# A change to a kernel

A Trainium2 kernel in raw Bass. Each change is traced through the code before it is run; then its result is given, and at the end why.

## The inputs

From the reference program:

~~~python
kernel_name = 'mk_cond_resid_d4_seqx_r2_0bb943'
~~~

The reference program's inputs, by name, type and shape:

~~~text
x: float32 [8, 512, 512]
fside_BxSxS_0: float32 [8, 512, 512]
itok_B_18_1004: int32 [8]
itok_B_0_5: int32 [8]
itok_B_0_8: int32 [8]
itok_B_0_3: int32 [8]
L0_cond_Wq: float32 [512, 512]
L0_cond_bq: float32 [512]
L0_cond_Wk: float32 [512, 512]
L0_cond_bk: float32 [512]
L0_cond_Wv: float32 [512, 512]
L0_cond_bv: float32 [512]
L0_cond_Wo: float32 [512, 512]
L0_cond_bo: float32 [512]
L0_cond_b_prev: float32 [1, 1, 512]
L0_cond_b_self: float32 [1, 1, 512]
L1_cond_braak_embed: float32 [6, 512]
L2_cond_W1: float32 [10, 512, 128]
L2_cond_b1: float32 [10, 128]
L2_cond_W2: float32 [10, 128, 512]
L2_cond_b2: float32 [10, 512]
L2_cond_gamma: float32 [10, 512]
L2_cond_beta: float32 [10, 512]
L3_cond_lora_A: float32 [4, 16, 512]
L3_cond_lora_B: float32 [4, 512, 16]
L3_cond_lang_embed: float32 [4, 512]
~~~

## The kernel

This version passes the check below. Parts that the changes do not touch are left out, as marked.

~~~python
from contextlib import ExitStack
import concourse.bass as bass
from concourse import mybir
F32 = mybir.dt.float32
F16 = mybir.dt.float16
I32 = mybir.dt.int32
ALU = mybir.AluOpType
ACT = mybir.ActivationFunctionType
AX_X = mybir.AxisListType.X
B, S, D = 8, 512, 512
H, DH = 16, 32
P = 128
NT = S // P
ND = D // P
NG, NJ = H // 4, 4
# ... lines 16 to 18 left out
EPS = 1e-5
# ... lines 20 to 25 left out
LOW_ROW = 32
NROWS = LOW_ROW + H
# ... lines 28 to 55 stand in the diff
        if maxima:
# ... lines 57 to 66 stand in the diff
        uses[bank].append(step)
    n = m = 0
    for step in order_mid(False, True):
        if step[0] == "MROW":
            give(2, step)
        elif step[0] in ("IN", "Q", "K", "KS", "VS", "V", "SROW"):
# ... lines 73 to 77 left out
    for g in range(NG):
        give(3, ("SELF", g))
    for g in range(NG):
# ... lines 81 to 83 left out
        for k in range(NT):
            give(4, ("ST", g, k, 0))
# ... lines 86 to 92 stand in the diff
        if step[0] in ring:
            give(ring[step[0]][step[1] % 2], step)
    for step in order_mid(True, False):
        if step[0] != "NORM":
            give(2, step)
# ... lines 98 to 103 stand in the diff
    with ctx:
        def sb(name, shape, dt=F32):
            return ctx.enter_context(nc.sbuf_tensor(name, shape, dt))
        def sem(name):
            return ctx.enter_context(nc.semaphore(name))
        ident = sb("ident", [P, P])
        w_hi = sb("w_hi", [P, 4, ND, D], F16)
        w_lo = sb("w_lo", [P, 4, ND, D], F16)
# ... lines 112 to 119 left out
        tiles_in = sb("tiles_in", [P, NT, D])
        xT = sb("xT", [P, 2, ND, S], F16)
        fT = sb("fT", [P, 2, ND, S], F16)
# ... lines 123 to 127 left out
        V = sb("V", [P, NT, D])
# ... lines 129 to 137 left out
        x1 = sb("x1", [P, NT, D])
# ... lines 139 to 147 left out
        st = sb("st", [P, 2, 8])
# ... lines 149 to 153 left out
        gr = sb("gr", [P, D])
        br = sb("br", [P, D])
# ... lines 156 to 172 left out
        mask16 = half[0:B, 0, 0, :]
        mask_dram = nc.dram_tensor("mask_rows", (B, S), F16, kind="Internal").ap()
        lone = {k: ctx.enter_context(nc.psum_tensor(f"bank{k}", [P, 512], F32)) for k in range(4)}
        pair = {k: ctx.enter_context(nc.psum_tensor(f"banks{k}", [P, 2, 512], F32)) for k in (4, 6)}
        full = {k: sem(f"full{k}") for k in USES}
        free = {k: sem(f"free{k}") for k in USES}
        def bank(step):
            k = WHERE[step][0]
# ... lines 181 to 193 stand in the diff
            return free[WHERE[step][0]]
        vec_in = sem("vec_in")
# ... lines 196 to 210 left out
        tile_in = [sem(f"tile_in{n}") for n in range(NT)]
        in_hi = sem("in_hi")
        qk_hi = sem("qk_hi")
        qk_lo = sem("qk_lo")
# ... lines 215 to 240 left out
        xb_done = sem("xb_done")
        xg_done = sem("xg_done")
        mean_done = sem("mean_done")
        sq_done = sem("sq_done")
        newton = sem("newton")
# ... lines 246 to 253 stand in the diff
                wait_full(eng, ("PV", g), i)
            else:
# ... lines 256 to 258 left out
        def hi_lo(eng, out_ap, left, right, close, fresh=True):
# ... lines 260 to 267 left out
        def _(eng):
# ... lines 269 to 272 left out
            eng.affine_select(out=ident[:, :], in_=ident[:, :], compare_op=ALU.not_equal, fill=1.0,
                              base=0, pattern=[[-1, P]], channel_multiplier=1).then_inc(sel_ready, 1)
            for n, low in enumerate((0, LOW_ROW)):
                for g in range(NG):
                    v = head_rows32[:, g, :].rearrange("h (j d) -> h j d", j=NJ)
                    eng.wait_ge(sel_ready, 1 + NG * n + g)
                    eng.affine_select(out=v, in_=v, compare_op=ALU.not_equal, fill=1.0 / RS, base=-g - low,
                                      pattern=[[-NG, NJ], [0, DH]], channel_multiplier=1).then_inc(sel_ready, 1)
            eng.wait_ge(sel_ready, 1 + 2 * NG)
            eng.iota(kpos, pattern=[[1, S]], base=0, channel_multiplier=0,
                     allow_small_or_imprecise_dtypes=True).then_inc(sel_ready, 1)
            def mid(tail, head, i):
                b = i + 1 if tail else i
# ... lines 286 to 292 stand in the diff
                    elif step[0] == "X2T":
                        t = step[1]
                        if t >= 2:
                            wait_read(eng, ("ADP", t - 2), i)
                        else:
                            wait_used(eng, NSTEP - 1, i)
                        if t == 0:
                            eng.wait_ge(par_in, i * 96 + 96)
# ... lines 301 to 316 stand in the diff
                    eng.tensor_tensor(x1[:, t, :], x1[:, t, :], bo_rows[:, :], ALU.add).then_inc(x_bo, 1)
            eng.wait_ge(vec_in, 6 * 16)
            mid(False, True, 0)
# ... lines 320 to 327 stand in the diff
        def _(eng):
            for n, (v, r) in enumerate(((bq, bq), (bk, bk), (bv, bv), (b_self, b_self), (b_prev, b_prev))):
                flat = v if len(v.shape) == 1 else v.rearrange("a c n -> (a c n)")
                eng.dma_start(vecs[4 * n:4 * n + 4, :], flat.rearrange("(t p) -> t p", p=P)).then_inc(vec_in, 16)
            eng.dma_start(bo_rows[:, :], bo.rearrange("(a n) -> a n", a=1).to_broadcast([P, D])).then_inc(vec_in, 16)
            eng.dma_start(idx[:, 0:B], stage_.rearrange("(a n) -> a n", a=1)).then_inc(idx_in, 16)
            eng.dma_start(idx[:, B:2 * B], lang_.rearrange("(a n) -> a n", a=1)).then_inc(idx_in, 16)
            eng.dma_start(idx[:, 2 * B:3 * B], rlang_.rearrange("(a n) -> a n", a=1)).then_inc(idx_in, 16)
# ... lines 336 to 345 left out
            def load_tile(n, b):
                src = x if n < NT else f
                t = n % NT
                if isinstance(b, int):
                    rows = src[b, t * P:(t + 1) * P, :]
                else:
                    rows = src[bass.ds(b, 1), t * P:(t + 1) * P, :].rearrange("a p n -> (a p) n")
                eng.dma_start(tiles_in[:, t, :], rows).then_inc(tile_in[t], 16)
            def whole(src, b):
                if isinstance(b, int):
                    return src[b].rearrange("(t p) n -> p t n", p=P)
                return src[bass.ds(b, 1), :, :].rearrange("a (t p) n -> p (a t) n", p=P)
# ... lines 358 to 369 stand in the diff
                            else:
                                eng.wait_ge(rows_ready, 5 + H)
# ... lines 372 to 378 stand in the diff
                                    eng.dma_start(KQ[r * DH:(r + 1) * DH, j, g, :, :],
                                                  half[j * DH:(j + 1) * DH, g % 2, parts, :]
                                                  ).then_inc(stacked[g], 16)
                    elif step[0] == "MROW":
# ... lines 383 to 385 left out
                    elif step[0] == "LORA":
                        t = step[1]
                        wait_read(eng, step, i)
                        if isinstance(i, int):
# ... lines 390 to 396 stand in the diff
                rlang = eng.value_load(idx[0:1, bass.ds(i + 2 * B, 1)], min_val=0, max_val=RLANGS - 1)
                wait_read(eng, ("MROW",), i)
                eng.dma_start(x1[:, :, :], whole(x, i)).then_inc(x_in, 16)
# ... lines 400 to 409 left out
                eng.dma_start(w2[:, :], W2[bass.ds(lang, 1), :, :].rearrange("a p n -> (a p) n")).then_inc(par_in, 16)
                eng.dma_start(b1c[:, :], b1[bass.ds(lang, 1), :].rearrange("a (p o) -> (a p) o", o=1)
# ... lines 412 to 458 stand in the diff
                                       scale=1.0 / WS if k else SCALE / WS).then_inc(read(step), 1)
                    elif kind == "VS":
                        wait_full(eng, step, b)
                        eng.activation(vsT[:, step[1], :], bank(step)[:, :], ACT.Copy, scale=1.0 / WS
                                       ).then_inc(read(step), 1)
                    elif kind == "V":
                        wait_full(eng, step, b)
                        eng.activation(V[:, step[1], :], bank(step)[:, :], ACT.Copy, scale=1.0 / WS
                                       ).then_inc(read(step), 1)
                    elif kind == "SMAX":
                        _, g, u = step
# ... lines 470 to 516 left out
            def attention(i):
                wait_read(eng, ("MROW",), i)
                for n in range(NSTEP):
# ... lines 520 to 522 left out
                    for u in range(2):
                        step = ("ST", g, k, u)
                        wait_full(eng, step, i)
                        eng.activation(big[:, n % 2, 2 * u:2 * u + 2, :], bank(step)[:, :, :], ACT.Exp
                                       ).then_inc(read(step), 1)
                    if k == 2 and g >= 1:
                        att_half(g - 1, i)
                wait_full(eng, ("PREPB",), i)
                eng.activation(lowB[0:RANK, :], lone[2][0:RANK, :], ACT.Copy).then_inc(read(("PREPB",)), 1)
# ... lines 532 to 542 stand in the diff
                    elif kind == "WO":
                        wait_read(eng, ("PREPA",), i)
                        wait_read(eng, step, i)
                        if t >= 2:
                            wait_full(eng, ("X1T", t - 2), i)
                        eng.activation(q1[:, t % 2, :], x1[:, t, :], ACT.Identity, bias=ecol[:, t:t + 1]
                                       ).then_inc(q1_done, 1)
                    elif kind == "S1":
                        eng.wait_ge(max1, i * NT + t + 1)
                        if t >= 2:
                            wait_full(eng, ("P1T", t - 2), i)
                        eng.activation(p1[:, t % 2, :], bank(step)[:, :], ACT.Exp, bias=nmax[:, t % 2:t % 2 + 1],
                                       accum_out=rsum[:, t % 2:t % 2 + 1]).then_inc(read(step), 1)
                    elif kind == "P1T":
                        wait_full(eng, step, i)
                        if t >= 2:
# ... lines 559 to 571 stand in the diff
            eng.memset(KQ[MASK_ROW:P, :, :, 1, :], BIG).then_inc(rows_ready, 1)
            eng.memset(KQ[MASK_ROW:P, :, :, 0, :], 1.0).then_inc(rows_ready, 1)
# ... lines 574 to 585 left out
            eng.tensor_scalar(mask16, kpos, lens_f[:, 0:1], -BIG, ALU.is_ge, ALU.mult).then_inc(mask_made, 1)
            for n in range(4):
                eng.wait_ge(w_hi_done, n + 1)
                eng.scalar_tensor_tensor(out=w_lo[:, n, :, :], in0=stage32[n % 2], scalar=WS, in1=w_hi[:, n, :, :],
                                         op0=ALU.mult, op1=ALU.subtract).then_inc(w_lo_done, 1)
                if n == 1:
                    eng.wait_ge(cols_full, 1)
                    eng.tensor_copy(cols[:, :], lone[0][:, 0:20]).then_inc(cols_done, 1)
                    eng.wait_ge(cols_done, 1)
                    eng.wait_ge(bias_full, 3)
                    eng.tensor_tensor(t2[:, 0:4], lone[1][:, 0:4], cols[:, 0:4], ALU.add).then_inc(cols_done, 1)
                    eng.tensor_tensor(bias_k[:, :], lone[1][:, 4:8], cols[:, 4:8], ALU.add).then_inc(bias_done, 1)
                    eng.tensor_tensor(t2[:, 4:8], lone[1][:, 8:12], cols[:, 4:8], ALU.add).then_inc(cols_done, 1)
                    eng.wait_ge(cols_done, 3)
                    eng.tensor_scalar(bias_q[:, :], t2[:, 0:4], SCALE, None, ALU.mult).then_inc(bias_done, 1)
# ... lines 601 to 617 stand in the diff
                        if g >= 2:
                            eng.wait_ge(stacked[g - 2], b * DMAS_PER_STACK + DMAS_PER_STACK)
                        elif tail:
                            eng.wait_ge(stacked[NG - 2 + g], i * DMAS_PER_STACK + DMAS_PER_STACK)
                        eng.tensor_copy(half[:, g % 2, 0 if k else 2, :], qk32[:, 2 if k else g % 2, :]
                                        ).then_inc(qk_hi, 1)
                    elif kind == "KS":
                        g = step[1]
                        wait_full(eng, step, b)
                        if g >= 1:
                            wait_full(eng, ("SELF", g - 1), b)
                        elif tail:
                            wait_full(eng, ("SELF", NG - 1), i)
                        eng.scalar_tensor_tensor(out=prod[:, :], in0=bank(step)[:, :], scalar=bias_ks[:, g:g + 1],
                                                 in1=qk32[:, g % 2, :], op0=ALU.add, op1=ALU.mult
                                                 ).then_inc(read(step), 1)
                    elif kind == "SMAX":
                        _, g, u = step
                        t, q = divmod(u, 2)
                        wait_full(eng, step, b)
                        eng.tensor_reduce(nmx[:, t, 2 * q * NG + g:2 * q * NG + g + NG + 1:NG],
                                          bank(step)[:, :, :], AX_X, ALU.max, negate=True).then_inc(max_done, 1)
                    elif kind == "MROW":
                        wait_full(eng, step, b)
# ... lines 642 to 647 stand in the diff
                        eng.tensor_tensor(self2[:, 1, :], shift[:, :], bank(step)[0:H, :], ALU.subtract
                                          ).then_inc(read(step), 1)
                        eng.tensor_tensor(self2[:, 0, :], shift[:, :], self2[:, 0, :], ALU.subtract
                                          ).then_inc(self_diff, 2)
                    elif kind == "SROW":
                        wait_full(eng, step, b)
                        eng.wait_ge(self_exp, b + 1)
                        eng.tensor_tensor(norms[:, 0, :], bank(step)[0:H, :], self2[:, 1, :], ALU.mult
                                          ).then_inc(read(step), 1)
                        wait_read(eng, step, b)
                        eng.tensor_tensor(norms[:, 0, :], norms[:, 0, :], self2[:, 0, :], ALU.add).then_inc(den, 1)
# ... lines 659 to 664 left out
                        eng.scalar_tensor_tensor(out=norms16[LOW_ROW:NROWS, :, :], in0=norms[:, :, :], scalar=RS,
                                                 in1=norms16[0:H, :, :], op0=ALU.mult, op1=ALU.subtract
                                                 ).then_inc(norms_lo, 1)
                    elif kind == "ADP":
                        t = step[1]
# ... lines 670 to 676 stand in the diff
                        wait_read(eng, step, i)
                        eng.tensor_scalar(st[:, t % 2, 1:2], st[:, t % 2, 0:1], -1.0 / D, None, ALU.mult
# ... lines 679 to 709 stand in the diff
                eng.tensor_copy(spread[:, g, :], lone[2][:, :]).then_inc(read(("NORMS", g)), 1)
                wait_full(eng, ("SELFW", g), i)
                wait_read(eng, ("VS", g), i)
                eng.tensor_tensor(vsT[:, g, :], lone[3][:, :], vsT[:, g, :], ALU.mult
                                  ).then_inc(read(("SELFW", g)), 1)
            def finish_group(g, i):
                wait_full(eng, ("PV", g), i)
                wait_read(eng, ("NORMS", g), i)
                eng.tensor_tensor(t1[:, :], bank(("PV", g))[:, :], spread[:, g, :], ALU.mult
                                  ).then_inc(read(("PV", g)), 1)
                wait_read(eng, ("PV", g), i)
                wait_read(eng, ("SELFW", g), i)
                eng.tensor_tensor(t2[:, :], t1[:, :], vsT[:, g, :], ALU.add).then_inc(att_f32, 1)
                eng.wait_ge(att_hi, i * NG + g + 1)
                eng.scalar_tensor_tensor(out=aT[:, 1, g, :], in0=t2[:, :], scalar=cols[:, 8 + g:9 + g],
                                         in1=aT[:, 0, g, :], op0=ALU.add, op1=ALU.subtract).then_inc(att_lo, 1)
            def attention(i):
                for g in range(NG):
# ... lines 728 to 737 stand in the diff
                                                 in1=x1[:, t, :], op0=ALU.mult, op1=ALU.add
                                                 ).then_inc(read(step), 1)
                    elif kind == "X1T":
                        eng.wait_ge(q1_hi, i * NT + t + 1)
                        eng.tensor_tensor(q1T[:, t % 2, 1, :, :], bank(step)[:, :].rearrange("p (t n) -> p t n", t=ND),
                                          q1T[:, t % 2, 0, :, :], ALU.subtract).then_inc(read(step), 1)
                    elif kind == "S1":
                        wait_full(eng, step, i)
                        if t >= 2:
                            wait_read(eng, ("S1", t - 2), i)
                        eng.tensor_reduce(nmax[:, t % 2:t % 2 + 1], bank(step)[:, :], AX_X, ALU.max,
                                          negate=True).then_inc(max1, 1)
                    elif kind == "P1T":
                        wait_read(eng, ("S1", t), i)
                        eng.reciprocal(rrec[:, t % 2:t % 2 + 1], rsum[:, t % 2:t % 2 + 1]).then_inc(rec1, 1)
                    elif kind == "PV1":
                        eng.wait_ge(rec1, i * NT + t + 1)
                        wait_full(eng, step, i)
                        eng.wait_ge(q1_done, i * NT + t + 1)
# ... lines 757 to 769 stand in the diff
            eng.wait_ge(sel_ready, 2 + 2 * NG)
            eng.wait_ge(vec_in, 96)
            eng.transpose(lone[0][:, 0:20], vecs[:, :], ident[0:20, 0:20]).then_inc(cols_full, 1)
# ... lines 773 to 784 left out
            def weights(w, d, n):
                at = slice(n * P, (n + 1) * P)
                return w_hi[:, w, d, at], w_lo[:, w, d, at]
            def transpose4(step, src, signal):
                for d in range(4):
                    mm = eng.transpose(bank(step)[:, d * P:(d + 1) * P], src[:, d * P:(d + 1) * P], ident[:, :])
                mm.then_inc(signal, 1)
            def mid(tail, head, i):
                b = i + 1 if tail else i
# ... lines 794 to 803 stand in the diff
                        src = xT if kind == "K" else fT
                        if kind == "Q" and g == 0:
                            wait_read(eng, ("IN", 2 * NT - 2), b)
                            wait_read(eng, ("IN", 2 * NT - 1), b)
                        wait_free(eng, step, b)
                        hi_lo(eng, bank(step)[:, :], [weights(w, d, g) for d in range(ND)],
                              [(src[:, 0, d, :], src[:, 1, d, :]) for d in range(ND)], True
                              ).then_inc(done(step), 1)
                    elif kind == "V":
                        t = step[1]
                        at = slice(t * P, (t + 1) * P)
                        wait_free(eng, step, b)
                        hi_lo(eng, bank(step)[:, :], [(xT[:, 0, d, at], xT[:, 1, d, at]) for d in range(ND)],
                              [(w_hi[:, 2, d, :], w_lo[:, 2, d, :]) for d in range(ND)], True
                              ).then_inc(done(step), 1)
# ... lines 819 to 825 left out
                    elif kind == "SMAX":
                        _, g, u = step
# ... lines 828 to 849 left out
                    elif kind == "X2T":
                        t = step[1]
                        wait_read(eng, ("PV1", t), i)
                        wait_free(eng, step, i)
                        transpose4(step, x1[:, t, :], done(step))
                    elif kind == "HID":
# ... lines 856 to 859 left out
                        for d in range(ND):
                            mm = eng.matmul(lone[2][:, 0:P], w1[:, d, :], x2T[:, t % 2, d * P:(d + 1) * P],
                                            start=(d == 0), stop=(d == ND - 1))
                        mm.then_inc(done(step), 1)
                    elif kind == "ADP":
                        wait_free(eng, step, i)
                        eng.matmul(lone[2][:, :], hT[:, step[1] % 2, :], w2[:, :], start=True, stop=True
                                   ).then_inc(done(step), 1)
                    elif kind == "X3T":
# ... lines 869 to 875 stand in the diff
                        for d in range(ND):
                            mm = eng.matmul(lone[2][0:RANK, 0:P], ecol[:, 4 + d * RANK:4 + (d + 1) * RANK],
                                            x3T[:, t % 2, d * P:(d + 1) * P], start=(d == 0), stop=(d == ND - 1))
                        mm.then_inc(done(step), 1)
                    elif kind == "LORA":
# ... lines 881 to 883 left out
                        eng.matmul(lone[2][:, :], lowT[:, step[1] % 2, :], lowB[:, :], start=True, stop=True
                                   ).then_inc(done(step), 1)
# ... lines 886 to 914 left out
            def small_tables(i):
# ... lines 916 to 920 left out
                mm.then_inc(done(("PREPB",)), 1)
# ... lines 922 to 925 left out
                mm.then_inc(done(("PREPA",)), 1)
            def attention(i):
                eng.wait_ge(shift_in, i * 16 + 16)
                scores(0, i)
                for n in range(NSTEP):
# ... lines 931 to 933 left out
                    if 2 <= n < 2 + NG:
# ... lines 935 to 944 stand in the diff
                        wait_free(eng, ("WO", t - t % 2), i)
                        hi_lo(eng, bank(("WO", t))[:, t % 2, :],
                              [(aT[:, 0, g, at], aT[:, 1, g, at]) for g in range(NG - 1)],
                              [(w_hi[:, 3, g, :], w_lo[:, 3, g, :]) for g in range(NG - 1)], False)
                    elif kind == "WO":
                        g, at = NG - 1, slice(t * P, (t + 1) * P)
                        if t == 0:
                            eng.wait_ge(att_lo, i * NG + NG)
                        hi_lo(eng, bank(step)[:, t % 2, :], [(aT[:, 0, g, at], aT[:, 1, g, at])],
                              [(w_hi[:, 3, g, :], w_lo[:, 3, g, :])], True, fresh=False).then_inc(done(step), 1)
                    elif kind == "X1T":
                        eng.wait_ge(q1_done, i * NT + t + 1)
                        wait_free(eng, step, i)
                        transpose4(step, q1[:, t % 2, :], done(step))
                    elif kind == "S1":
                        wait_read(eng, ("X1T", t), i)
                        wait_free(eng, step, i)
                        hi_lo(eng, bank(step)[:, :],
                              [(q1T[:, t % 2, 0, d, :], q1T[:, t % 2, 1, d, :]) for d in range(ND)],
                              [(fT[:, 0, d, :], fT[:, 1, d, :]) for d in range(ND)], True).then_inc(done(step), 1)
                    elif kind == "P1T":
                        wait_read(eng, ("S1", t), i)
                        wait_free(eng, step, i)
                        transpose4(step, p1[:, t % 2, :], done(step))
                    elif kind == "PV1":
                        if t == 0:
                            eng.wait_ge(f_in, i * 16 + 16)
                        wait_read(eng, ("P1T", t), i)
                        wait_free(eng, step, i)
                        for k in range(NT):
# ... lines 975 to 987 stand in the diff
        'L0_cond_bo', 'L0_cond_b_prev', 'L0_cond_b_self', 'L1_cond_braak_embed', 'L2_cond_W1', 'L2_cond_b1',
        'L2_cond_W2', 'L2_cond_b2', 'L2_cond_gamma', 'L2_cond_beta', 'L3_cond_lora_A', 'L3_cond_lora_B',
        'L3_cond_lang_embed']
_OUTS = [((B, S, D), 'float32')]
def kernel(**inputs):
# ... lines 993 to 998 left out
    for name in _INS:
        a = _np.ascontiguousarray(inputs[name])
        arrays[f"in_{name}_dram"] = a
        args.append(nc.dram_tensor(f"in_{name}_dram", a.shape, _mybir.dt.from_np(a.dtype), kind="ExternalInput").ap())
    for n, (shape, dtype) in enumerate(_OUTS):
        dt = _mybir.dt.from_np(_np.dtype(dtype))
        args.append(nc.dram_tensor(f"out_{n}_dram", shape, dt, kind="ExternalOutput").ap())
# ... lines 1006 to 1009 left out
~~~

## The check

Each version is built for the chip and then run in the instruction-level simulator with its race detector on. The run must end, and the outputs must be finite and agree with the reference within bounds. A version can fail by a data race, a semaphore race, a deadlock, NaN or inf, wrong values, a read of memory that it has not written, or a refusal by the build. The simulator fills memory that was never written with NaN and refuses most reads of bytes that still belong to an earlier tile.

## Change 1, to the kernel above

~~~diff
--- before.py
+++ after.py
@@ -28,28 +28,28 @@
 def order_mid(tail, head):
     adapters = []
     if tail:
-        for t in range(0, NT, 2):
-            adapters += [("X2T", t), ("HID", t), ("ADP", t), ("X2T", t + 1), ("HID", t + 1), ("ADP", t + 1),
-                         ("NORM", t), ("NORM", t + 1), ("X3T", t), ("LOW", t), ("LORA", t),
-                         ("X3T", t + 1), ("LOW", t + 1), ("LORA", t + 1)]
+        adapters = [("X2T", 0), ("HID", 0), ("ADP", 0), ("X2T", 1), ("HID", 1), ("ADP", 1), ("NORM", 0),
+                    ("X2T", 2), ("HID", 2), ("X2T", 3), ("HID", 3), ("X3T", 0), ("LOW", 0), ("ADP", 2),
+                    ("LORA", 0), ("X3T", 1), ("ADP", 3), ("NORM", 2), ("LOW", 1), ("LORA", 1),
+                    ("X3T", 2), ("LOW", 2), ("LORA", 2), ("X3T", 3), ("LOW", 3), ("LORA", 3)]
     if not head:
         return adapters
-    main = [("IN", n) for n in range(2 * NT)]
-    for g in range(0, NG, 2):
-        main += [("Q", g), ("K", g), ("Q", g + 1), ("K", g + 1), ("KS", g), ("VS", g), ("KS", g + 1), ("VS", g + 1)]
-    main += [("V", t) for t in range(NT - 1)]
+    main = [("IN", n) for n in range(NT, 2 * NT)]
+    for g in range(NG):
+        main += [("K", g), ("Q", g), ("KS", g)]
+    main += [("VS", g) for g in range(NG)] + [("V", t) for t in range(2)]
     maxima = [("SMAX", g, u) for g in range(NG) for u in range(2 * NT)]
-    opens = {g: main.index(("K", g)) + (4, 4, 5, 5)[g] for g in range(NG)}
+    opens = {g: main.index(("Q", g)) + OPEN[g] for g in range(NG)}
     out = []
     for i, step in enumerate(main):
         out.append(step)
-        if step[0] == "VS":
-            out.append(("SELF", step[1]))
-        if adapters and not (adapters[0][0] == "X3T" and i < 2 * NT + 1):
+        if i >= NT + 3 and step[0] == "K" or step == ("VS", 0):
+            out.append(("SELF", (step[1] - 1) % NG))
+        if adapters:
             out.append(adapters.pop(0))
             if adapters and adapters[0][0] == "NORM":
                 out.append(adapters.pop(0))
-        for _ in range(2):
+        for _ in range(MAXIMA_PER_STEP):
             if maxima and i >= opens[maxima[0][1]]:
                 out.append(maxima.pop(0))
     while maxima or adapters:
@@ -57,10 +57,13 @@
             out.append(maxima.pop(0))
         if adapters:
             out.append(adapters.pop(0))
-    return out + [("MROW",), ("V", NT - 1), ("SROW",)]
-ORDER_L1 = [("WOP", 0), ("WOP", 1), ("WO", 0), ("WOP", 2), ("WO", 1), ("WOP", 3), ("WO", 2), ("WO", 3),
-            ("X1T", 0), ("X1T", 1), ("S1", 0), ("X1T", 2), ("S1", 1), ("P1T", 0), ("X1T", 3), ("S1", 2),
-            ("PV1", 0), ("P1T", 1), ("S1", 3), ("PV1", 1), ("P1T", 2), ("PV1", 2), ("P1T", 3), ("PV1", 3)]
+    return out + [("MROW",), ("V", 2), ("V", 3), ("SROW",)]
+OPEN = (4, 4, 4, 4)
+MAXIMA_PER_STEP = 3
+ORDER_L1 = [("WOP", 0), ("WOP", 1), ("WO", 0), ("WOP", 2), ("WO", 1), ("WOP", 3), ("X1T", 0), ("WO", 2),
+            ("X1T", 1), ("WO", 3), ("S1", 0), ("X1T", 2), ("S1", 1), ("X1T", 3), ("P1T", 0), ("NIN", 0),
+            ("S1", 2), ("PV1", 0), ("P1T", 1), ("NIN", 1), ("S1", 3), ("PV1", 1), ("P1T", 2), ("NIN", 2),
+            ("PV1", 2), ("P1T", 3), ("NIN", 3), ("PV1", 3)]
 def plan_banks():
     uses = {k: [] for k in (0, 1, 2, 3, 4, 6)}
     def give(bank, step):
@@ -86,7 +89,7 @@
             give(6, ("ST", g, k, 1))
     give(2, ("PREPB",))
     give(3, ("PREPA",))
-    ring = {"X1T": (0, 1), "P1T": (1, 0), "S1": (2, 3), "PV1": (4, 6)}
+    ring = {"X1T": (0, 1), "P1T": (2, 3), "S1": (2, 3), "PV1": (4, 6), "NIN": (0, 1)}
     for t in range(NT):
         give((4, 6)[t // 2], ("WO", t))
     for step in ORDER_L1:
@@ -98,6 +101,7 @@
     where = {step: (k, c) for k, steps in uses.items() for c, step in enumerate(steps)}
     return where, {k: len(steps) for k, steps in uses.items()}
 WHERE, USES = plan_banks()
+BEFORE = {k: NT // 2 if k < 2 else 0 for k in USES}
 def build_program(nc, x, f, len_, stage_, lang_, rlang_, Wq, bq, Wk, bk, Wv, bv, Wo, bo, b_prev, b_self,
                   embed, W1, b1, W2, b2, gamma, beta, lora_A, lora_B, lang_embed, out):
     ctx = ExitStack()
@@ -181,13 +185,13 @@
             return lone[k] if k < 4 else pair[k]
         def wait_free(eng, step, b):
             k, c = WHERE[step]
-            eng.wait_ge(free[k], b * USES[k] + c)
+            eng.wait_ge(free[k], b * USES[k] + (BEFORE[k] + c))
         def wait_full(eng, step, b):
             k, c = WHERE[step]
-            eng.wait_ge(full[k], b * USES[k] + c + 1)
+            eng.wait_ge(full[k], b * USES[k] + (BEFORE[k] + c + 1))
         def wait_read(eng, step, b):
             k, c = WHERE[step]
-            eng.wait_ge(free[k], b * USES[k] + c + 1)
+            eng.wait_ge(free[k], b * USES[k] + (BEFORE[k] + c + 1))
         def done(step):
             return full[WHERE[step][0]]
         def read(step):
@@ -246,8 +250,8 @@
         normed = sem("normed")
         scaled = sem("scaled")
         x3_done = sem("x3_done")
-        stored = [sem("stored0"), sem("stored1")]
-        NEWTON = 12
+        stored = sem("stored")
+        NEWTON = 15
         def wait_used(eng, n, i):
             g, k = divmod(n, NT)
             if k == NT - 1:
@@ -286,7 +290,7 @@
                 for step in order_mid(tail, head):
                     if step[0] in ("Q", "K"):
                         g, k = step[1], int(step[0] == "K")
-                        eng.wait_ge(qk_hi, b * 2 * NG + 2 * g + k + 1)
+                        eng.wait_ge(qk_hi, b * 2 * NG + 2 * g + 2 - k)
                         hi = 0 if k else 2
                         eng.tensor_tensor(half[:, g % 2, hi + 1, :], qk32[:, 2 if k else g % 2, :],
                                           half[:, g % 2, hi, :], ALU.subtract).then_inc(qk_lo, 1)
@@ -301,16 +305,18 @@
                         wait_read(eng, ("PV1", t), i)
                         eng.tensor_tensor(xb[:, t % 2, :], x1[:, t, :], b2r[:, :], ALU.add).then_inc(xb_done, 1)
                     elif step[0] == "NORM":
-                        t = step[1]
-                        wait_full(eng, ("X2T", t), i)
-                        eng.wait_ge(xb_done, i * NT + t + 1)
-                        eng.tensor_tensor(x1[:, t, :], x1[:, t, :], br[:, :], ALU.add).then_inc(xg_done, 1)
-                        eng.wait_ge(normed, i * NT + t + 1)
-                        eng.tensor_tensor(y[:, t % 2, :], y[:, t % 2, :], gr[:, :], ALU.mult).then_inc(scaled, 1)
-                        eng.wait_ge(scaled, i * NT + t + 1)
-                        eng.wait_ge(xg_done, i * NT + t + 1)
-                        eng.tensor_tensor(y[:, t % 2, :], y[:, t % 2, :], x1[:, t, :],
-                                          ALU.add).then_inc(x3_done, 1)
+                        for t in (step[1], step[1] + 1):
+                            wait_full(eng, ("X2T", t), i)
+                            eng.wait_ge(xb_done, i * NT + t + 1)
+                            eng.tensor_tensor(x1[:, t, :], x1[:, t, :], br[:, :], ALU.add).then_inc(xg_done, 1)
+                        for t in (step[1], step[1] + 1):
+                            eng.wait_ge(normed, i * NT + t + 1)
+                            eng.tensor_tensor(y[:, t % 2, :], y[:, t % 2, :], gr[:, :], ALU.mult
+                                              ).then_inc(scaled, 1)
+                            eng.wait_ge(scaled, i * NT + t + 1)
+                            eng.wait_ge(xg_done, i * NT + t + 1)
+                            eng.tensor_tensor(x1[:, t, :], y[:, t % 2, :], x1[:, t, :], ALU.add
+                                              ).then_inc(x3_done, 1)
             def add_bo(i):
                 eng.wait_ge(x_in, i * 16 + 16)
                 for t in range(NT):
@@ -320,8 +326,6 @@
             with eng.Fori(0, B - 1) as i:
                 add_bo(i)
                 mid(True, True, i)
-                for n in range(2):
-                    eng.wait_ge(stored[n], i * (NT // 2 * 16) + NT // 2 * 16)
             add_bo(B - 1)
             mid(True, False, B - 1)
         @block.sync
@@ -358,12 +362,9 @@
             def mid(tail, head, i):
                 b = i + 1 if tail else i
                 for step in order_mid(tail, head):
-                    if step[0] == "IN" and step[1] < NT:
-                        wait_full(eng, step, b)
-                        load_tile(step[1] + NT, b)
-                    elif step[0] in ("Q", "K"):
+                    if step[0] in ("Q", "K"):
                         g, k = step[1], int(step[0] == "K")
-                        if g == 0 and k == 0:
+                        if g == 0 and k:
                             row = mask_dram[bass.ds(b, 1), :] if tail else mask_dram[b:b + 1, :]
                             if tail:
                                 wait_full(eng, ("ST", NG - 1, NT - 1, 1), i)
@@ -372,7 +373,7 @@
                             eng.dma_start(KQ[MASK_ROW:MASK_ROW + 1, :, :, 0, :].rearrange("o j g n -> o (j g) n"),
                                           row.to_broadcast([H, S]).rearrange("(o h) n -> o h n", o=1)
                                           ).then_inc(mask_in, 16)
-                        if k:
+                        if not k:
                             eng.wait_ge(qk_lo, b * 2 * NG + 2 * g + 2)
                             for r, parts in enumerate((slice(0, 3, 2), slice(1, 3), slice(0, 4, 3))):
                                 for j in range(NJ):
@@ -390,7 +391,7 @@
                             dst = out[i, t * P:(t + 1) * P, :]
                         else:
                             dst = out[bass.ds(i, 1), t * P:(t + 1) * P, :].rearrange("a p n -> (a p) n")
-                        eng.dma_start(dst, y[:, t % 2, :]).then_inc(stored[t % 2], 16)
+                        eng.dma_start(dst, x1[:, t, :]).then_inc(stored, 16)
             def params(i):
                 stage = eng.value_load(idx[0:1, bass.ds(i, 1)], min_val=0, max_val=STAGES - 1)
                 lang = eng.value_load(idx[0:1, bass.ds(i + B, 1)], min_val=0, max_val=LANGS - 1)
@@ -412,47 +413,55 @@
                               ).then_inc(par_in, 16)
                 for dst, src in ((b2r, b2), (gr, gamma), (br, beta)):
                     eng.dma_start(dst[:, :], src[bass.ds(lang, 1), :].to_broadcast([P, D])).then_inc(par_in, 16)
+            def swap_tiles(i):
+                for n in range(NT):
+                    wait_full(eng, ("NIN", n), i)
+                    load_tile(n + NT, i + 1)
             def prefetch(i):
                 for t in range(NT):
                     wait_full(eng, ("IN", NT + t), i)
                     load_tile(t, i + 1)
             for t in range(NT):
                 load_tile(t, 0)
+            swap_tiles(-1)
             mid(False, True, 0)
             with eng.Fori(0, B - 1) as i:
                 params(i)
                 prefetch(i)
+                swap_tiles(i)
                 mid(True, True, i)
             params(B - 1)
             mid(True, False, B - 1)
-            for n in range(2):
-                eng.wait_ge(stored[n], B * NT // 2 * 16)
+            eng.wait_ge(stored, B * NT * 16)
         @block.scalar
         def _(eng):
             for n in range(4):
                 eng.wait_ge(w_in[n % 2], 16 * (n // 2 + 1))
                 eng.activation(w_hi[:, n, :, :], stage32[n % 2], ACT.Copy, scale=WS).then_inc(w_hi_done, 1)
             eng.wait_ge(bias_done, 3)
+            def take_high(step, b, big_t):
+                n = step[1] % NT
+                wait_full(eng, step, b)
+                eng.activation(big_t[:, 0, :, n * P:(n + 1) * P], bank(step)[:, :].rearrange("p (t n) -> p t n", t=ND),
+                               ACT.Copy).then_inc(in_hi, 1)
             def mid(tail, head, i):
                 b = i + 1 if tail else i
                 for step in order_mid(tail, head):
                     kind = step[0]
                     if kind == "IN":
-                        n = step[1]
-                        dst = (xT if n < NT else fT)[:, 0, :, (n % NT) * P:(n % NT + 1) * P]
-                        wait_full(eng, step, b)
-                        eng.activation(dst, bank(step)[:, :].rearrange("p (t n) -> p t n", t=ND), ACT.Copy
-                                       ).then_inc(in_hi, 1)
+                        take_high(step, b, fT)
                     elif kind in ("Q", "K"):
                         g, k = step[1], int(kind == "K")
                         wait_full(eng, step, b)
-                        if k:
-                            eng.wait_ge(qk_lo, b * 2 * NG + 2 * g)
-                        elif g >= 2:
-                            eng.wait_ge(qk_lo, b * 2 * NG + 2 * g - 3)
+                        if k and g >= 1:
+                            eng.wait_ge(qk_lo, b * 2 * NG + 2 * g - 1)
+                        elif k and tail:
+                            eng.wait_ge(qk_lo, b * 2 * NG - 1)
+                        elif not k and g >= 2:
+                            eng.wait_ge(qk_lo, b * 2 * NG + 2 * g - 2)
                             wait_read(eng, ("KS", g - 2), b)
-                        elif tail:
-                            eng.wait_ge(qk_lo, i * 2 * NG + 2 * NG - 3 + 2 * g)
+                        elif not k and tail:
+                            eng.wait_ge(qk_lo, i * 2 * NG + 2 * NG - 2 + 2 * g)
                             wait_read(eng, ("KS", NG - 2 + g), i)
                         eng.activation(qk32[:, 2 if k else g % 2, :], bank(step)[:, :], ACT.Identity,
                                        bias=(bias_k if k else bias_q)[:, g:g + 1],
@@ -532,11 +541,13 @@
                 wait_full(eng, ("PREPA",), i)
                 eng.activation(ecol[:, :], lone[3][:, 0:4 + 4 * RANK], ACT.Copy).then_inc(read(("PREPA",)), 1)
                 att_half(NG - 1, i)
-            def layer1(i):
+            def layer1(i, head):
                 for step in ORDER_L1:
                     kind = step[0]
                     t = step[-1]
-                    if kind == "X1T":
+                    if kind == "NIN" and head:
+                        take_high(step, i, xT)
+                    elif kind == "X1T":
                         wait_full(eng, step, i)
                         eng.activation(q1T[:, t % 2, 0, :, :], bank(step)[:, :].rearrange("p (t n) -> p t n", t=ND),
                                        ACT.Copy).then_inc(q1_hi, 1)
@@ -559,13 +570,15 @@
                             wait_full(eng, ("PV1", t - 2), i)
                         eng.activation(p1T[:, t % 2, :, :], bank(step)[:, :].rearrange("p (t n) -> p t n", t=NT),
                                        ACT.Copy).then_inc(read(step), 1)
+            for n in range(NT):
+                take_high(("NIN", n), -1, xT)
             mid(False, True, 0)
             with eng.Fori(0, B - 1) as i:
                 attention(i)
-                layer1(i)
+                layer1(i, True)
                 mid(True, True, i)
             attention(B - 1)
-            layer1(B - 1)
+            layer1(B - 1, False)
             mid(True, False, B - 1)
         @block.vector
         def _(eng):
@@ -601,17 +614,18 @@
                     eng.tensor_scalar(bias_ks[:, :], t2[:, 4:8], WS, None, ALU.mult).then_inc(bias_done, 1)
             eng.wait_ge(bias_done, 3)
             eng.wait_ge(mask_out, 16)
+            def take_low(step, b, big_t, high_count):
+                n = step[1] % NT
+                at = slice(n * P, (n + 1) * P)
+                eng.wait_ge(in_hi, high_count)
+                eng.tensor_tensor(big_t[:, 1, :, at], bank(step)[:, :].rearrange("p (t n) -> p t n", t=ND),
+                                  big_t[:, 0, :, at], ALU.subtract).then_inc(read(step), 1)
             def mid(tail, head, i):
                 b = i + 1 if tail else i
                 for step in order_mid(tail, head):
                     kind = step[0]
                     if kind == "IN":
-                        n = step[1]
-                        big_t = xT if n < NT else fT
-                        at = slice((n % NT) * P, (n % NT + 1) * P)
-                        eng.wait_ge(in_hi, b * 2 * NT + n + 1)
-                        eng.tensor_tensor(big_t[:, 1, :, at], bank(step)[:, :].rearrange("p (t n) -> p t n", t=ND),
-                                          big_t[:, 0, :, at], ALU.subtract).then_inc(read(step), 1)
+                        take_low(step, b, fT, b * 2 * NT + step[1] + 1)
                     elif kind in ("Q", "K"):
                         g, k = step[1], int(kind == "K")
                         wait_read(eng, step, b)
@@ -642,6 +656,7 @@
                         wait_read(eng, ("SELF", NG - 1), b)
                         if tail:
                             eng.wait_ge(shift_in, b * 16)
+                            eng.wait_ge(stored, b * NT * 16)
                         eng.tensor_tensor(shift[:, :], bank(step)[0:H, :], self2[:, 0, :], ALU.min
                                           ).then_inc(self_neg, 1)
                         eng.wait_ge(self_neg, b + 1)
@@ -670,7 +685,7 @@
                         wait_full(eng, step, i)
                         eng.wait_ge(xb_done, i * NT + t + 1)
                         if t >= 2:
-                            eng.wait_ge(stored[t % 2], i * NT // 2 * 16 + (t // 2) * 16)
+                            eng.wait_ge(x3_done, i * NT + t - 1)
                         eng.scalar_tensor_tensor(out=y[:, t % 2, :], in0=lone[2][:, :], scalar=1.0,
                                                  in1=xb[:, t % 2, :], op0=ALU.mult, op1=ALU.add,
                                                  accum_out=st[:, t % 2, 0:1]).then_inc(read(step), 1)
@@ -679,31 +694,32 @@
                                           ).then_inc(mean_done, 1)
                     elif kind == "NORM":
                         t = step[1]
-                        s_ = st[:, t % 2, :]
-                        si = s_.bitcast(I32)
-                        var, r, c = s_[:, 3:4], s_[:, 4:5], s_[:, 5:6]
-                        base = i * (NT * NEWTON) + t * NEWTON
-                        eng.wait_ge(sq_done, i * NT + t + 1)
-                        eng.tensor_scalar(var, s_[:, 2:3], 1.0 / D, EPS, ALU.mult, ALU.add).then_inc(newton, 1)
+                        si = st[:, :, :].bitcast(I32)
+                        var, r, c, c_int, r_int = (st[:, :, 3], st[:, :, 4], st[:, :, 5], si[:, :, 5], si[:, :, 4])
+                        base = i * (NT // 2 * NEWTON) + t // 2 * NEWTON
+                        eng.wait_ge(sq_done, i * NT + t + 2)
+                        eng.tensor_scalar(var, st[:, :, 2], 1.0 / D, EPS, ALU.mult, ALU.add).then_inc(newton, 1)
                         eng.wait_ge(newton, base + 1)
-                        eng.tensor_scalar(si[:, 5:6], si[:, 3:4], 1, None, ALU.logical_shift_right).then_inc(newton, 1)
+                        eng.tensor_scalar(c_int, si[:, :, 3], 1, None, ALU.logical_shift_right).then_inc(newton, 1)
                         eng.wait_ge(newton, base + 2)
-                        eng.tensor_scalar(si[:, 4:5], si[:, 5:6], -1, 0x5F3759DF, ALU.mult, ALU.add).then_inc(newton, 1)
+                        eng.tensor_scalar(r_int, c_int, -1, 0x5F3759DF, ALU.mult, ALU.add).then_inc(newton, 1)
                         for n in range(3):
-                            eng.wait_ge(newton, base + 3 + 3 * n)
-                            eng.scalar_tensor_tensor(out=c, in0=r, scalar=r, in1=var, op0=ALU.mult,
-                                                     op1=ALU.mult).then_inc(newton, 1)
-                            eng.wait_ge(newton, base + 4 + 3 * n)
+                            eng.wait_ge(newton, base + 3 + 4 * n)
+                            eng.tensor_tensor(c, r, r, ALU.mult).then_inc(newton, 1)
+                            eng.wait_ge(newton, base + 4 + 4 * n)
+                            eng.tensor_tensor(c, c, var, ALU.mult).then_inc(newton, 1)
+                            eng.wait_ge(newton, base + 5 + 4 * n)
                             eng.tensor_scalar(c, c, -0.5, 1.5, ALU.mult, ALU.add).then_inc(newton, 1)
-                            eng.wait_ge(newton, base + 5 + 3 * n)
+                            eng.wait_ge(newton, base + 6 + 4 * n)
                             eng.tensor_tensor(r, r, c, ALU.mult).then_inc(newton, 1)
                         eng.wait_ge(newton, base + NEWTON)
-                        eng.tensor_scalar(y[:, t % 2, :], y[:, t % 2, :], s_[:, 1:2], r, ALU.add, ALU.mult
-                                          ).then_inc(normed, 1)
+                        for n in range(2):
+                            eng.tensor_scalar(y[:, n, :], y[:, n, :], st[:, n, 1:2], st[:, n, 4:5], ALU.add, ALU.mult
+                                              ).then_inc(normed, 1)
                     elif kind == "LORA":
                         t = step[1]
                         wait_full(eng, step, i)
-                        eng.tensor_tensor(y[:, t % 2, :], lone[2][:, :], y[:, t % 2, :], ALU.add
+                        eng.tensor_tensor(x1[:, t, :], lone[2][:, :], x1[:, t, :], ALU.add
                                           ).then_inc(read(step), 1)
             def take_norms(g, i):
                 wait_full(eng, ("NORMS", g), i)
@@ -728,10 +744,12 @@
                     take_norms(g, i)
                 for g in range(NG):
                     finish_group(g, i)
-            def layer1(i):
+            def layer1(i, head):
                 for step in ORDER_L1:
                     kind, t = step[0], step[-1]
-                    if kind == "WO":
+                    if kind == "NIN" and head:
+                        take_low(step, i, xT, i * 2 * NT + (2 * NT + t + 1))
+                    elif kind == "WO":
                         eng.wait_ge(x_bo, i * NT + t + 1)
                         wait_full(eng, step, i)
                         eng.scalar_tensor_tensor(out=x1[:, t, :], in0=bank(step)[:, t % 2, :], scalar=1.0 / WS,
@@ -757,13 +775,15 @@
                         eng.scalar_tensor_tensor(out=x1[:, t, :], in0=bank(step)[:, 0, :],
                                                  scalar=rrec[:, t % 2:t % 2 + 1], in1=x1[:, t, :],
                                                  op0=ALU.mult, op1=ALU.add).then_inc(read(step), 1)
+            for n in range(NT):
+                take_low(("NIN", n), -1, xT, n + 1)
             mid(False, True, 0)
             with eng.Fori(0, B - 1) as i:
                 attention(i)
-                layer1(i)
+                layer1(i, True)
                 mid(True, True, i)
             attention(B - 1)
-            layer1(B - 1)
+            layer1(B - 1, False)
             mid(True, False, B - 1)
         @block.tensor
         def _(eng):
@@ -794,10 +814,10 @@
                 for step in order_mid(tail, head):
                     kind = step[0]
                     if kind == "IN":
-                        n = step[1]
-                        eng.wait_ge(tile_in[n % NT], b * 32 + (16 if n < NT else 32))
+                        n = step[1] - NT
+                        eng.wait_ge(tile_in[n], b * 32 + 32)
                         wait_free(eng, step, b)
-                        transpose4(step, tiles_in[:, n % NT, :], done(step))
+                        transpose4(step, tiles_in[:, n, :], done(step))
                     elif kind in ("Q", "K", "KS", "VS"):
                         g = step[1]
                         w = {"Q": 0, "K": 1, "KS": 1, "VS": 2}[kind]
@@ -869,7 +889,7 @@
                         t = step[1]
                         eng.wait_ge(x3_done, i * NT + t + 1)
                         wait_free(eng, step, i)
-                        transpose4(step, y[:, t % 2, :], done(step))
+                        transpose4(step, x1[:, t, :], done(step))
                     elif kind == "LOW":
                         t = step[1]
                         wait_free(eng, step, i)
@@ -935,10 +955,17 @@
                         spread_norms(n - 2, i)
                     if n == NSTEP - 3:
                         small_tables(i)
-            def layer1(i):
+            def next_x(step, i):
+                n = step[1]
+                eng.wait_ge(tile_in[n], i * 32 + 48)
+                wait_free(eng, step, i)
+                transpose4(step, tiles_in[:, n, :], done(step))
+            def layer1(i, head):
                 for step in ORDER_L1:
                     kind, t = step[0], step[-1]
-                    if kind == "WOP":
+                    if kind == "NIN" and head:
+                        next_x(step, i)
+                    elif kind == "WOP":
                         at = slice(t * P, (t + 1) * P)
                         if t == 0:
                             eng.wait_ge(att_lo, i * NG + NG - 1)
@@ -975,13 +1002,15 @@
                             mm = eng.matmul(bank(step)[:, 0, :], p1T[:, t % 2, k, :], f_keep[:, k, :],
                                             start=(k == 0), stop=(k == NT - 1))
                         mm.then_inc(done(step), 1)
+            for n in range(NT):
+                next_x(("NIN", n), -1)
             mid(False, True, 0)
             with eng.Fori(0, B - 1) as i:
                 attention(i)
-                layer1(i)
+                layer1(i, True)
                 mid(True, True, i)
             attention(B - 1)
-            layer1(B - 1)
+            layer1(B - 1, False)
             mid(True, False, B - 1)
 _INS = ['x', 'fside_BxSxS_0', 'itok_B_18_1004', 'itok_B_0_5', 'itok_B_0_8', 'itok_B_0_3',
         'L0_cond_Wq', 'L0_cond_bq', 'L0_cond_Wk', 'L0_cond_bk', 'L0_cond_Wv', 'L0_cond_bv', 'L0_cond_Wo',
~~~

### Trace

1. Hunks in diff order.
 - `order_mid`: adapters reordered (NORM per pair); IN only 4..7; K, Q, KS per group; SELF moved; V 2 and V 3 after MROW.
 - `ORDER_L1`: adds `("NIN", 0..3)`. Rings: NIN on banks 0/1, P1T on 2/3.
 - `BEFORE` is 2 for banks 0/1, and enters every full/free wait.
 - `stored` becomes one semaphore; `NEWTON` becomes 15.
 - gpsimd: `qk_hi` count, pairwise NORM writing x1, loss of the `stored` wait.
 - sync: mask row at K0, stack at Q, store from x1, `swap_tiles`.
 - scalar and vector: `take_high`/`take_low`, new `qk_lo` counts, `stored` wait in MROW, paired Newton, LORA into x1.
 - tensor: `next_x`, and X3T reading x1.

2. Do the bank counts match the prologue? In `plan_banks`, the printed gives put NIN 0, 2 last on bank 0 (after X1T 0, X1T 2) and NIN 1, 3 last on bank 1; the tail pass gives bank 2 only. With U uses, NIN 0 has c = U-2. At b=-1, `wait_free` gives -U+2+U-2 = 0 and `wait_full` gives 1; NIN 2 gives 1 and 2. Batch 0's first use waits for 2 frees, and NIN 0 in batch 0 waits for U. The next batch's first use waits U+2. The numbering is continuous. The last batch skips NIN, and nothing waits for it later.

3. `in_hi`: prologue 1..4, IN of batch 0 5..8, NIN of batch 0 9..12, IN of batch 1 13..16. `take_low` waits `b*8+step[1]+1` = 5..8, then `i*8+8+t+1` = 9..12. These agree.

4. `tile_in[n]`: x gives 16, f 32, next x 48, next f 64. `next_x` waits `i*32+48`: 16 at i=-1, 48 at i=0. IN waits 32, then 64. Each reload follows `wait_full` of the transpose that read the tile. For sync, params and prefetch precede `swap_tiles(i)`, so the DMAs printed there that layer 1 consumes are already issued; the stacks after it belong to batch i+1. Some lines in params are left out. No cycle appears in the printed lines.

5. K0 now precedes the only explicit `if kind == "Q" and g == 0` wait. Is xT written by then? IN 4..7 take banks 0/1 (the giving lines are left out). If they alternate, IN's `wait_free` on bank 0 needs NIN 0 and 2 read, and on bank 1 NIN 1 and 3. Those reads are incremented by `take_low`, which itself waited for `in_hi`. Both halves of xT therefore precede K0. Q0 still waits for fT.

6. Overwriting xT in layer 1: K and V of batch i are earlier on TensorE. The Trainium skill's TensorE page states that matmuls start and complete in program order, so full(NIN) implies those reads ended. fT is overwritten by IN only after S1 by the same rule.

7. Swapped K/Q. `qk_hi`: K g is 2g+1, Q g is 2g+2, matching `2 * g + 2 - k`. Scalar K g overwrites slot 2 after `2g-1`, the low part of K g-1; in the tail, b*8-1 is K 3 of the previous batch. Q g waits `2g-2`, the low part of Q g-2, plus KS g-2; the tail value 6+2g matches Q 2 and Q 3. Sync stacks at Q after 2g+2, so all four `half` parts exist. The mask wait moves to K0, still before the first stack.

8. Interleaving by hand: IN 4 X2T 0, IN 5 HID 0, IN 6 ADP 0, IN 7 X2T 1, K0 HID 1, Q0 ADP 1 NORM 0, KS0 X2T 2, K1 SELF 0 HID 2, Q1 X2T 3, KS1 HID 3, K2 SELF 1 X3T 0, Q2 LOW 0, KS2 ADP 2, K3 SELF 2 LORA 0, Q3 X3T 1, KS3 ADP 3 NORM 2, VS0 SELF 3 LOW 1, VS1 LORA 1, VS2 X3T 2, VS3 LOW 2, V0 LORA 2, V1 X3T 3, then LOW 3, LORA 3. Vector KS g waits for SELF g-1, which is earlier. Every printed dependency points backwards in this list, so no circular wait shows.

9. Bank 2 follows this list in the plan too. ADP 2 needs hT from HID 2: X2T 3's free wait already required that read. LOW 1 needs x3T 1: ADP 3's free wait required X3T 1 read. HID 2 rewrites hT[0] after ADP 0 on the in-order tensor queue; LOW 2 likewise follows LORA 0.

10. y and st reuse: ADP 2 waits `x3_done` i*4+1, ADP 3 i*4+2. Those imply `scaled`, `normed` and gpsimd's last read of that y slot, and the st columns 1 and 4 of that slot were consumed. gpsimd reaches X2T 2 only after NORM 0, which depends on vector NORM 0, earlier.

11. Newton: 3 opening increments plus 3×4 is 15. Waits 3+4n through 6+4n each name the immediately preceding write; final wait is base+15. `sq_done` at t+2 covers both tiles. The operands are [P,2] strided SBUF views; per-tile scalars are [P,1] fp32. Bitcast offsets 3, 4, 5 match the float columns.

12. x1 as output buffer. gpsimd adds br after X2T is full and `xb_done`, then writes x3 after `xg_done`. X3T waits `x3_done`; vector LORA waits full LORA, behind X3T on tensor; sync stores after the LORA read. Could params(i+1) reload x1 too early? Vector MROW now has `eng.wait_ge(stored, b * NT * 16)`: at b=1 it needs 64, all four stores, then releases `read(MROW)`, which params waits for. The DMA page's warning about shared semaphores concerns intermediate counts; 64 is the full total with no later store issued. The same chain replaces the removed gpsimd wait. The end waits 512 = 8×64.

13. Layer 1: WO 2 on scalar waits X1T 0 full, which is before it; WO 3 waits X1T 1, also before. X1T 2 rewrites q1T[0] behind S1 0, X1T 3 behind S1 1. Bank 2 runs S1 0, P1T 0, S1 2, P1T 2, and bank 3 the odd ones, matching the list. The reciprocals of P1T 0 and 1 precede max1 of S1 2 and 3, so rsum is safe. The prologue NIN writes banks 0/1 where IN 0 and IN 1 did; the tensor preamble's lines are left out, and the new code starts at the same point.

14. Weighing: no count or buffer fails on the printed lines. The riskiest new access is the reload of x1 over stores still in flight, closed by the `stored` wait in MROW. Next is K0's xT read, closed by IN's `wait_free` with `BEFORE`. Remaining doubt lies in left-out handlers and aliases. The forecast is a pass.

Verdict before the run: it passes the check (chance of passing: 86 in 100).

### Result

The version passed the check.

## Why change 1 passed

A near version deadlocked:

~~~text
DeadlockException: Deadlock detected!
simulate(): machine quiescent with 60 timeline(s) still parked — deadlock:
  core 0 I-103: parked on SemWait { wait: SyncWait { sync_type: semaphore, id: 134, ant_name: Some("qk_hi"), wait_mode: sem_ge_imm, wait_value: Some(5), wait_reg: None }, receive_overhead_ns: 35 }
  core 0 I-1792: parked on SemWait { wait: SyncWait { sync_type: semaphore, id: 103, ant_name: Some("full3"), wait_mode: sem_ge_imm, wait_value: Some(1), wait_reg: None }, receive_overhead_ns: 7 }
[cut]
~~~

From that version to this one:

~~~diff
--- before.py
+++ after.py
@@ -44,6 +44,6 @@
     for i, step in enumerate(main):
         out.append(step)
-        if step[0] == "VS":
-            out.append(("SELF", step[1]))
+        if i >= NT + 3 and step[0] == "K" or step == ("VS", 0):
+            out.append(("SELF", (step[1] - 1) % NG))
         if adapters:
             out.append(adapters.pop(0))
~~~

Most fragile is where `("SELF", g)` stands in `order_mid`. Rule, from the code: vector's KS g waits for SELF g-1 (`wait_full(eng, ("SELF", g - 1), b)`), so tensor must be able to issue SELF g-1 without that KS being read.

Here, main index 7 is K 1, which equals `NT + 3`, so `(step[1] - 1) % NG` emits SELF 0 after K 1, two steps before KS 1. K 2 and K 3 emit SELF 1 and 2; `step == ("VS", 0)` emits SELF 3.

The near version put SELF g after VS g, but every KS now precedes every VS. Vector therefore stops at KS 1 on SELF 0, which tensor has only after VS 0; tensor cannot get that far while vector releases nothing.

The message fits. `full3` >= 1 is the SELF 0 wait, if SELF 0 is bank 3's first use (`give(3, ("SELF", g))`; other gives are left out), and the parked instruction is likely vector's KS 1. `qk_hi` >= 5 is gpsimd at K 2: vector had counted K 0, Q 0, K 1, Q 1. Tensor's own parked wait is cut. In the kernel before the change the same SELF-after-VS lines were safe, because VS g, hence SELF g, stood before KS g+1.

The trace in hindsight. The forecast was right. Step 8 decided it: its list has "K1 SELF 0 HID 2, Q1 X2T 3, KS1 HID 3" and it names that vector KS g waits for SELF g-1, the dependency that the near version breaks; it did not single it out as the riskiest place, and step 14 named the x1 reload instead. Recounted: `BEFORE` gives 1 and 2 at b=-1, Newton is 15, `stored` needs 64 at b=1 and 512 at the end. Steps 4, 5 and 13 lean on left-out lines (parts of params, the IN bank gives, the tensor preamble). The pass settles those doubts for the simulator; on a chip, not run.

To carry over. When steps shared by several engines' in-order streams are regrouped, list each wait inside a step on another step's result, and check that the awaited step still stands earlier in the new order, as SELF g-1 does before KS g here.
